# A change to a kernel

A Trainium2 kernel in raw Bass. Each change is traced through the code before it is run; then its result is given, and at the end why.

## The inputs

The reference program's inputs, by name, type and shape:

~~~text
x: float32 [6250, 128]
src: int32 [200000]
dst: int32 [200000]
edge_weight: float32 [200000]
L0_gnn_weight: float32 [3, 128, 128]
L0_gnn_w_ih: float32 [384, 128]
L0_gnn_w_hh: float32 [384, 128]
L0_gnn_b_ih: float32 [384]
L0_gnn_b_hh: float32 [384]
L1_gnn_W0: float32 [128, 128]
L1_gnn_b0: float32 [128]
L1_gnn_W1: float32 [128, 128]
L1_gnn_b1: float32 [128]
L1_gnn_W2: float32 [128, 128]
L1_gnn_b2: float32 [128]
~~~

## The kernel

This version passes the check below. Parts that the changes do not touch are left out, as marked.

~~~python
from contextlib import ExitStack
import concourse.bass as bass
from concourse import mybir
F32 = mybir.dt.float32
I32 = mybir.dt.int32
I16 = mybir.dt.int16
F16 = mybir.dt.float16
BF16 = mybir.dt.bfloat16
ALU = mybir.AluOpType
ACT = mybir.ActivationFunctionType
P = 128
N_NODES = 6250
N_EDGES = 200000
# ... lines 14 to 22 left out
TILES = -(-N_NODES // P)
NODES = TILES * P
# ... lines 25 to 27 left out
GW = NODES // GROUPS
SUB = GW // 4
PARTS = GW // SUB
STRIPS = NODES // SUB
WIDE = TILES + 1
ROW = TILES * SUB
# ... lines 34 to 44 left out
RUN_LENGTHS = [RUN, RUN, RUN, RUN // 2]
RUN_STARTS = [0, RUN, 2 * RUN, 3 * RUN]
RUNS = len(RUN_LENGTHS)
REST = RUN_PAIRS - (RUNS - 1) * P
assert 2 * REST == P
ROUNDS = sum(RUN_LENGTHS)
SPAN_PAIRS = 112
# ... lines 52 to 58 left out
WIN = 2
SLOTS = P
SHARE = SLOTS // WIN
OWN = SHARE - 1
LANES = SPAN_PAIRS
GATHERS = NODES // WIN // LANES
WINDOWS = GATHERS * LANES
FOREIGN = P
LEAP = 336
REACH = 416
LEAPS = -(-N_EDGES // LEAP)
# ... lines 70 to 87 stand in the diff
OUT_CHUNKS = [(0, 3), (3, PT)]
Y_BANKS = [6, 7, 6, 7, 0, 1, 6, 7, 2, 3, 2, 3, 4, 5]
EB = 125
BLOCKS = N_EDGES // EB
CHUNK = 4
CHUNKS = [(c, min(CHUNK, TILES - c)) for c in range(0, TILES, CHUNK)]
NC = len(CHUNKS)
SECOND_BANKS = [1, 2, 3, 5] * 3 + [1]
THIRD_BANKS = [6, 7] * 6 + [6]
def gnn_program(nc, x, src, dst, firsts, nodes, edges, edge_weight, gnn_w, w_ih, w_hh, b_ih, b_hh,
                W0, b0, W1, b1, W2, b2, out):
    ctx = ExitStack()
    with ctx:
        def sb(name, shape, dt=F32):
            return ctx.enter_context(nc.sbuf_tensor(name, shape, dt))
# ... lines 103 to 123 left out
        xT = sb("xT", [P, NODES])
        shared = sb("shared", [P, NODES + 6 * GW])
        resT = shared[:, 0:NODES]
        def gate_buffer(i):
            return shared[:, NODES + i * GW:NODES + (i + 1) * GW]
        Y = sb("Y", [P, TILES, P])
        ring_flat = sb("ring", [P, (WIN * STRIPS_PER_GATHER + 1) * ROW])[:, :]
        ident = sb("ident", [P, P])
# ... lines 132 to 141 stand in the diff
        wcur, w_abs, w_row = (late[:, i * P:(i + 1) * P] for i in range(3))
        bih = sb("bih", [P, 3])
        bhh = sb("bhh", [P, 3])
        brz = sb("brz", [P, 2])
# ... lines 146 to 168 left out
        leap_f = sb("leap_f", [LANES, 1])
        leap_i = sb("leap_i", [LANES, 2], I32)
        leap_start = sb("leap_start", [LANES, 2])
        steps_in = sb("steps_in", [LANES, WIN])
# ... lines 173 to 178 stand in the diff
        run_covered = sb("run_covered", [P, 1])
        own_i = sb("own_i", [LANES, WIN, GATHERS], I32)
        own_tile = sb("own_tile", [LANES, WIN, GATHERS], I32)
        own_row = sb("own_row", [LANES, WIN, GATHERS], I32)
        own_key = sb("own_key", [LANES, WIN, GATHERS + 1])
        own_lo = sb("own_lo", [LANES, WIN, GATHERS + 1])
        ones = sb("ones", [P, 1])
        flag = sb("flag", [1, 1], I32)
# ... lines 187 to 189 left out
        dst_c = sb("dst_c", [EB, 1], I32)
        earlier = sb("earlier", [EB, EB])
        thresholds = sb("thresholds", [EB, STRIPS - 1])
        row_id = sb("row_id", [EB, 1])
        w_sum = sb("w_sum", [EB, 1])
        count = sb("count", [EB, 1])
# ... lines 196 to 204 stand in the diff
            v = shared[0:EB, i * EB:i * EB + width]
            return v if dt == F32 else v.bitcast(dt)
        src_r, dst_r = fallback(0, I32), fallback(1, I32)
        w_r, same, both, junk = (fallback(i) for i in range(2, 6))
        tjunk = fallback(6, F32, STRIPS - 1)
        ps = ctx.enter_context(nc.psum_tensor("ps", [P, 8, 512], F32))
# ... lines 211 to 213 left out
        s_xin = sem("s_xin")
# ... lines 215 to 223 left out
        s_setp = sem("s_setp")
        s_warm = sem("s_warm")
        s_pad = sem("s_pad")
        s_xt = sem("s_xt")
# ... lines 228 to 232 left out
        s_mkept = sem("s_mkept")
        s_mat = sem("s_mat")
# ... lines 235 to 275 left out
        s_cov = sem("s_cov")
        s_found = sem("s_found")
        s_flag = sem("s_flag")
# ... lines 279 to 289 left out
        s_cola = sem("s_cola")
# ... lines 291 to 311 left out
        s_fgate = sem("s_fgate")
        s_frz = sem("s_frz")
        s_fgv = sem("s_fgv")
        s_fn = sem("s_fn")
        s_slab_h = [sem(f"s_slab_h{i}") for i in range(2 * HALVES)]
        s_used_h = sem("s_used_h")
        s_act = sem("s_act")
        s_mark_dve = sem("s_mark_dve")
        s_mark_pool = sem("s_mark_pool")
# ... lines 321 to 327 stand in the diff
        KEY_STEPS = 6
        INDEX_STEPS = 3
# ... lines 330 to 342 stand in the diff
        SC_FIRST = 11
        STAT = 2 * PT + 2
        STAT1_AT = [0, 8, 18]
        STAT1 = 18
        LAST_ACT = 5
        DENSE = GROUPS - 2
# ... lines 349 to 360 left out
        def slab(s):
            h0, h1 = SLAB_TILES[s]
            at = (s + SLABS // 2) % SLABS * PARTS * SH * SUB
            return ring_flat[:, at:at + PARTS * (h1 - h0) * SUB].rearrange("p (u h c) -> p u h c", u=PARTS, c=SUB)
        def counts_slab(r, s):
            return ring_flat[:, counts_at[r]:counts_at[r] + counts_size].bitcast(F16)\
# ... lines 367 to 377 stand in the diff
        run_nodes = run_nodes.bitcast(I16)
        near = near[0:LANES, :].bitcast(I16).rearrange("p (b e) -> p b e", b=2)
        hot_lo = hot_lo.bitcast(BF16).rearrange("p (b w x) -> p b w x", b=BUFS, w=BATCH)
        hot = hot.bitcast(BF16).rearrange("p (b w k x) -> p b w k x", b=BUFS, w=BATCH, k=KINDS)
# ... lines 382 to 396 left out
        def values(par, kind, k, width):
            v = columns[:, par, kind, k * BATCH:(k + 1) * BATCH, :].rearrange("p w (o t) -> p w o t", o=1)
            return v.to_broadcast([P, BATCH, width // 2, 2])
# ... lines 400 to 406 stand in the diff
            return edges_now[:, par, :, 1:2].rearrange("p e o -> p (e o)")
        def nodes_of(par, d):
            return edges_now[:, par, d * SHARE:d * SHARE + OWN, 2:3].bitcast(I16)[:, :, 0:1].rearrange("p e o -> p (e o)")
# ... lines 410 to 418 stand in the diff
            return v.rearrange("p (q j d) -> p q d j", d=WIN, j=UNIT)
        def by_unit(v):
            return v.rearrange("p (q j d) -> p q j d", d=WIN, j=UNIT)
        Y_high = y_flat[:, 0:NODES // 2].bitcast(F16).rearrange("p (t f) -> p t f", f=P)
# ... lines 423 to 428 left out
        def tile_cols(t, n=1):
            return slice(t * P, (t + n) * P)
        block = ctx.enter_context(nc.Block())
        @block.sync
        def _(sp):
            sp.dma_start(firsts_s[:, :], firsts.rearrange("(o b) -> o b", o=1).to_broadcast([LANES, LEAPS]))\
              .then_inc(s_first, 16)
            sp.dma_start(gru_raw[:, 0:3, :], w_ih.rearrange("(c p) f -> p c f", p=P)).then_inc(s_in, 16)
            sp.dma_start(gru_raw[:, 3:6, :], w_hh.rearrange("(c p) f -> p c f", p=P)).then_inc(s_in, 16)
            for k, w in enumerate((W0, W1, W2)):
                sp.dma_start(w_raw[:, k, :], w).then_inc(s_in, 16)
            sp.dma_start(gw[:, :, :], gnn_w.rearrange("l i o -> i l o")).then_inc(s_in, 16)
            sp.wait_ge(s_wsrc, 2 * 16 * WIN)
            sp.wait_ge(s_pad, 1)
            sp.dma_start(Y[:, 0:FULL, :], x[0:FULL * P, :].rearrange("(t p) f -> p t f", p=P)).then_inc(s_xin, 16)
            sp.dma_start(Y[0:TAIL, FULL, :], x[FULL * P:N_NODES, :]).then_inc(s_xin, 16)
# ... lines 445 to 771 left out
        def _(pe):
# ... lines 773 to 948 left out
            def flip_sums(p, banks):
# ... lines 950 to 958 left out
                for bank, (k0, k1) in zip(banks, PAIR_CHUNKS):
                    for k in range(k0, k1):
                        mm = pe.transpose(ps[:, bank, (k - k0) * P:(k - k0 + 1) * P], xT[:, tile_cols(PT * p + k)],
                                          ident[:, :])
                mm.then_inc(s_flip0, 1)
            def first_messages(lo, hi):
                for c in range(lo, hi):
                    p, part = divmod(c, 2)
                    k0, k1 = PAIR_CHUNKS[part]
                    bank = Y_BANKS[c]
# ... lines 969 to 980 left out
                    for k in range(k0, k1):
                        mm = pe.matmul(ps[:, bank, (k - k0) * P:(k - k0 + 1) * P], xT[:, tile_cols(PT * p + k)], wcur[:, :],
                                       start=True, stop=True)
                    mm.then_inc(s_yp1, 1)
            def messages(l):
                pe.wait_ge(s_norm0, START + TILES)
                for j, (c, n) in enumerate(CHUNKS):
# ... lines 988 to 990 left out
                    for k in range(n):
                        mm = pe.matmul(ps[:, 2 + j % 6, k * P:(k + 1) * P], xT[:, tile_cols(c + k)],
# ... lines 993 to 998 left out
            def halves_of_group(l, i, par, parts, fresh=False):
                for s in parts:
                    h0, h1 = HALF_TILES[s]
                    pe.wait_ge(s_slab_h[HALVES * par + s], 16 * (PAIRS * l + i + 1))
                    for h in range(h0, h1):
# ... lines 1004 to 1010 left out
                        for part in (Y_high, Y_low):
                            mm = pe.matmul(ps[:, par, 0:GW], part[:, h, :], counts_slab(par, s)[:, :, h - h0, :],
                                           start=(h == 0 and part is Y_high), stop=(h == TILES - 1 and part is Y_low))
                    mm.then_inc(s_used_h, 1)
# ... lines 1015 to 1017 left out
            def flip_out(p, c):
# ... lines 1019 to 1022 left out
                for k in range(k0, k1):
                    mm = pe.transpose(ps[:, 4 + c, (k - k0) * P:(k - k0 + 1) * P], xT[:, tile_cols(PT * p + k)], ident[:, :])
                mm.then_inc(s_flip1, 1)
            def count_layers():
# ... lines 1027 to 1044 left out
                for i in range(PAIRS):
# ... lines 1046 to 1050 left out
                        count_group(l, i, 1)
                    else:
                        pe.wait_ge(s_act, l * GROUPS + 2 * i + 2)
                        halves_of_group(l, i, 1, (0,))
# ... lines 1055 to 1061 stand in the diff
                                      ident[0:LANES, 0:LANES])
# ... lines 1063 to 1073 stand in the diff
                                rhs = hot[slots, buf, w, 1 + part, 0:TILES]
                                sums = sums[:, 1, :]
                            mm = pe.matmul(sums, hot_lo[slots, buf, w, :], rhs,
                                           start=(part == 0), stop=(part == WPARTS - 1))
                mm.then_inc(s_bmm, 1)
            def add_tiles(slot, lo, hi):
                for h in range(lo, hi):
                    mm = pe.matmul(ps[:, AGG_BANK, 0:SPAN], Y[:, h, :],
                                   strip_w[:, bass.ds(slot, 1), :, h, :].rearrange("p o b c -> p (o b) c"),
# ... lines 1083 to 1118 stand in the diff
                    if k == FIRST_BATCH:
                        pe.wait_ge(s_fev, t)
                        pe.wait_ge(s_bev, EV * UNITS * (1 + BATCHES * t))
                    if k >= FIRST_BATCH:
                        lo, hi = (TILES * (k + e - FIRST_BATCH) // (BATCHES - FIRST_BATCH) for e in range(2))
                        add_tiles(slot, lo, hi)
            pe.wait_ge(s_in, 16 * N_IN)
            for j in range(12):
                raw = (gru_raw, w_raw, gw)[max(0, j // 3 - 1)][:, j if j < 6 else j % 3, :]
# ... lines 1128 to 1144 stand in the diff
            build_span(1, 1, None)
            pe.wait_ge(s_xt, NC)
            with pe.Fori(0, GATHERS // 2 - 1) as i:
                with pe.Fori(0, 2) as slot:
# ... lines 1149 to 1161 stand in the diff
            with pe.If(fits):
                second_gru_layer()
                last_gru_layer()
                count_layers()
            with pe.Else():
                fused_gates(GATHERS - 1)
                pe.wait_ge(s_fgv, START + GV * GATHERS)
# ... lines 1169 to 1184 left out
                for j, (c, n) in enumerate(CHUNKS):
                    pe.wait_ge(s_norm, GROUPS + -(-(c + n) * P // GW))
                    if j >= 4:
                        pe.wait_ge(s_outa, j - 3)
                    for k in range(n):
                        mm = pe.transpose(ps[:, 4 + j % 4, k * P:(k + 1) * P], xT[:, tile_cols(c + k)], ident[:, :])
                    mm.then_inc(s_outp, 1)
        @block.scalar
        def _(act):
# ... lines 1194 to 1200 left out
            act.activation(warm[:, :], eps_t[:, :], ACT.Sigmoid).then_inc(s_warm, 1)
# ... lines 1202 to 1205 left out
            def evac_runs(layer, group):
                bank = group - DENSE
# ... lines 1208 to 1250 left out
            def layer_norm(which):
                with act.Fori(0, GROUPS) as g:
                    act.wait_ge(s_cent, AHEAD + which * GROUPS + g + 1)
                    act.activation(group(y_flat, g), group(xT, g), ACT.Square).then_inc(s_sq, 1)
                act.wait_ge(s_var, which + 1)
                act.activation(y_flat[:, 0:GW], ps[:, 2, 0:GW], ACT.Sqrt, bias=eps_t[:, 0:1]).then_inc(s_std, 1)
# ... lines 1257 to 1260 left out
            def keep_norm(p, banks):
                act.wait_ge(s_stat0, STAT * (p + 1))
                for bank, (k0, k1) in zip(banks, PAIR_CHUNKS):
                    for k in range(k0, k1):
                        act.activation(res_tile(PT * p + k), ps[:, bank, (k - k0) * P:(k - k0 + 1) * P], ACT.Identity,
                                       bias=shifts[:, k:k + 1], scale=scales[:, bass.ds(PT * p + k, 1)]).then_inc(s_norm0, 1)
            def first_highs(lo, hi):
                for c in range(lo, hi):
                    p, part = divmod(c, 2)
                    act.wait_ge(s_yp1, c + 1)
                    act.wait_ge(s_stat0, STAT * (p + 1))
                    k0, k1 = PAIR_CHUNKS[part]
                    for k in range(k0, k1):
                        t = PT * p + k
                        act.activation(Y_high[:, t, :], ps[:, Y_BANKS[c], (k - k0) * P:(k - k0 + 1) * P], ACT.Copy,
# ... lines 1276 to 1282 stand in the diff
                take_chunks(1, 4, EARLY, SECOND_BANKS)
                keep_rows(0, 0, EARLY)
                take_chunks(1, EARLY, NC, SECOND_BANKS)
                keep_rows(0, EARLY, NC)
# ... lines 1287 to 1395 left out
                finish(PAIRS - 1, 1, k_end=LAST_ACT)
            def take_columns(t):
                act.wait_ge(s_colp, t + 1)
                act.activation(transposed, ps[:, COLUMN_BANK, 0:ROWS * LANES].rearrange("p (k w) -> p k w", k=ROWS), ACT.Copy)\
# ... lines 1400 to 1425 stand in the diff
                        fused_evac(n_gates)
                    if k == TRANSPOSE_AT:
# ... lines 1428 to 1434 stand in the diff
                    b, part = divmod(k, STRIP_BATCHES)
                    if part == 0:
                        act.wait_ge(s_sh[b], 16 * (t + 1))
# ... lines 1438 to 1446 stand in the diff
                return ps[:, bank, lo * P:hi * P].rearrange("p (c f) -> p c f", f=P)
            act.wait_ge(s_wtp, 1)
            act.activation(ih_turned, ps[:, 0, 0:3 * P], ACT.Copy).then_inc(s_wt, 1)
            act.activation(gw_turned, tiles_of(2, 1, 4), ACT.Copy).then_inc(s_wt, 1)
# ... lines 1451 to 1457 stand in the diff
                else:
                    act.activation(wT[:, 0:3, :], tiles_of(bank, 0, 3), ACT.Copy).then_inc(s_me, 1)
            take_columns(0)
            act.wait_ge(s_me, N_LAYERS)
# ... lines 1462 to 1475 stand in the diff
            fits = act.value_load(flag[0:1, 0:1], min_val=0, max_val=1)
            with act.If(fits):
                second_gru_layer()
# ... lines 1479 to 1485 stand in the diff
                with act.Fori(0, GROUPS) as g:
                    act.wait_ge(s_norm, g + 1)
                    act.activation(group(resT, g), group(xT, g), ACT.Copy).then_inc(s_res, 1)
# ... lines 1489 to 1504 left out
        def _(dve):
            dve.memset(Y[:, FULL, :], 0.0).then_inc(s_pad, 1)
            def take_node_major(layer):
                for j, (c, n) in enumerate(CHUNKS):
                    dve.wait_ge(s_yp, NC * layer + j + 1)
                    dve.tensor_copy(Y[:, c:c + n, :], ps[:, 6 + j % 2, 0:n * P].rearrange("p (c f) -> p c f", f=P))\
                       .then_inc(s_ye, 1)
            def mix(n):
# ... lines 1513 to 1515 left out
                dve.scalar_tensor_tensor(out=t_t, in0=ps[:, 5, 0:GW], scalar=bhh[:, 2:3], in1=r_t,
                                         op0=ALU.add, op1=ALU.mult).then_inc(s_gv, 1)
                dve.wait_ge(s_gv, START + GV * n + 1)
                dve.scalar_tensor_tensor(out=t_t, in0=ps[:, 4, 0:GW], scalar=bih[:, 2:3], in1=t_t,
                                         op0=ALU.add, op1=ALU.add).then_inc(s_gv, 1)
            def blend(n, g):
                xg = xT[:, bass.ds(g * GW, GW)]
                dve.wait_ge(s_n, START + n + 1)
                dve.tensor_tensor(xg, xg, n_t, ALU.subtract).then_inc(s_gv, 1)
                dve.wait_ge(s_gv, START + GV * n + 3)
# ... lines 1526 to 1738 left out
            def count_leaps(g):
# ... lines 1740 to 1744 left out
                dve.tensor_scalar(counted[:, :], firsts_s[:, :], bases[:, 0, bass.ds(g, 1)], 0.0, ALU.is_lt, ALU.add,
                                  accum_out=n_leaps[:, :]).then_inc(s_leap, 1)
            def count_steps(g, buf, use):
# ... lines 1748 to 1751 left out
                for d in range(WIN):
                    if not isinstance(g, int) or g or d:
                        dve.wait_ge(s_steps, WIN * g + d)
                    dve.tensor_scalar(counted[:, 0:REACH], near[:, buf, :], bases[:, d, bass.ds(g, 1)], 0.0, ALU.is_lt,
                                      ALU.add, accum_out=steps_in[:, d:d + 1]).then_inc(s_steps, 1)
# ... lines 1757 to 1775 left out
            def first_own():
                dve.tensor_copy(stage(weights_now), weights_of(0)).then_inc(s_own, 1)
# ... lines 1778 to 1780 left out
            def first_columns():
# ... lines 1782 to 1788 left out
                dve.wait_ge(s_cola, 1)
# ... lines 1790 to 1792 left out
                for p in range(WPARTS):
                    part = columns[:, 0, 2 + p:3 + p, :, :]
                    col_step(dve.tensor_copy(part, twice(rest).to_broadcast([P, 1, LANES, 2])))
                    if p < WPARTS - 1:
# ... lines 1797 to 1820 stand in the diff
                    if k == KEYS_AT:
                        dve.wait_ge(s_colp, t + 1)
                        make_keys(t + 1, 1 - par)
# ... lines 1824 to 1833 left out
                    dve.wait_ge(s_bmm, UNITS * (n + 1))
                    dve.tensor_tensor(in_pairs(hot[:, buf, :, 0, :]), every_window(iota_key, WIDE),
                                      values(par, 0, k, WIDE), ALU.is_equal).then_inc(s_hot, 1)
                    dve.tensor_tensor(in_pairs(hot_lo[:, buf, :, :]), every_window(iota_lo, P),
                                      values(par, 1, k, P), ALU.is_equal).then_inc(s_hot, 1)
                    dve.wait_ge(s_hot, HOT * n + 1)
                    for part in range(WPARTS):
                        dve.tensor_tensor(in_pairs(hot[:, buf, :, 1 + part, :]), in_pairs(hot[:, buf, :, 0, :]),
                                          values(par, 2 + part, k, WIDE), ALU.mult).then_inc(s_hot, 1)
# ... lines 1843 to 1848 left out
            dve.tensor_scalar(own_row[:, :, :], own_i[:, :, :], P - 1, None, ALU.bitwise_and).then_inc(s_key, 1)
            dve.wait_ge(s_key, 2)
            dve.tensor_scalar(own_key[:, :, real], own_tile[:, :, :], float(-FOREIGN), None, ALU.add).then_inc(s_key, 1)
# ... lines 1852 to 1862 left out
            dve.tensor_tensor(brz[:, :], bih[:, 0:2], bhh[:, 0:2], ALU.add).then_inc(s_brz, 1)
# ... lines 1864 to 1870 left out
            for run in range(RUNS):
                dve.wait_ge(s_run[run], 16)
                for d in range(WIN):
                    if run or d:
                        dve.wait_ge(s_runs, WIN * run + d)
                    dve.tensor_scalar(run_marks[:, 0:RUN_LENGTHS[run]], run_nodes[:, run_cols(run)], run_base[:, d, run:run + 1],
                                      0.0, ALU.is_equal, ALU.add, accum_out=run_found[:, d, run:run + 1]).then_inc(s_runs, 1)
            dve.tensor_reduce(covered[:, 0:1], found[:, :, real], mybir.AxisListType.XY, ALU.add).then_inc(s_found, 1)
            dve.tensor_reduce(covered[:, 1:2], found[:, :, 0:GATHERS - RUN_SPANS], mybir.AxisListType.XY, ALU.add).then_inc(s_found, 1)
# ... lines 1880 to 1886 stand in the diff
            fused_blend(GATHERS - 1)
            dve.wait_ge(s_fgv, START + GV * GATHERS)
            dve.wait_ge(s_flag, 1)
            fits = dve.value_load(flag[0:1, 0:1], min_val=0, max_val=1)
            with dve.If(fits):
# ... lines 1892 to 1896 left out
                dve.wait_ge(s_gv, START + GV * GROUPS)
                last_gru_layer()
                count_layers()
            with dve.Else():
# ... lines 1901 to 1904 left out
                dve.memset(ring_flat[:, 0:ROW], 0.0).then_inc(s_zfill, 1)
                with dve.Fori(0, BLOCKS) as b:
# ... lines 1907 to 1909 left out
                    done = [0]
                    def step(ins):
                        done[0] += 1
# ... lines 1913 to 1919 stand in the diff
                    for other, acc in ((w_r, w_sum), (both, count), (earlier, n_before)):
                        step(dve.tensor_tensor_reduce(junk, both, other[:, :], 1.0, 0.0, ALU.mult, ALU.add,
# ... lines 1922 to 1928 stand in the diff
                                           accum_out=strip))
                    step(dve.scalar_tensor_tensor(out=major, in0=strip, scalar=float(P), in1=lo_i[:, :],
# ... lines 1931 to 1937 stand in the diff
                    step(dve.scalar_tensor_tensor(out=minor, in0=hi_i[:, :], scalar=float(SUB), in1=col,
                                                  op0=ALU.mult, op1=ALU.add))
                    step(dve.tensor_scalar(rep, n_before[:, :], 0.0, None, ALU.is_gt))
# ... lines 1941 to 1953 left out
                with dve.Fori(0, N_LAYERS) as l:
                    dve.wait_ge(s_evac, FREE + (N_LAYERS + l) * GROUPS)
                    dve.tensor_copy(wcur[:, :], wT[:, bass.ds(6 + l, 1), :].rearrange("p o f -> p (o f)")).then_inc(s_cur, 1)
                    dve.tensor_copy(bcur[:, :], bg[:, bass.ds(l, 1)]).then_inc(s_cur, 1)
# ... lines 1958 to 1982 left out
~~~

## The check

Each version is built for the chip and then run in the instruction-level simulator with its race detector on. The run must end, and the outputs must be finite and agree with the reference within bounds. A version can fail by a data race, a semaphore race, a deadlock, NaN or inf, wrong values, a read of memory that it has not written, or a refusal by the build. The simulator fills memory that was never written with NaN and refuses most reads of bytes that still belong to an earlier tile.

## Change 1, to the kernel above

~~~diff
--- before.py
+++ after.py
@@ -70,18 +70,23 @@
 LAST_LEAP = (N_EDGES - REACH) // LEAP
 assert LAST_LEAP * LEAP + REACH == N_EDGES and REACH >= LEAP + SHARE
 AHEAD_SPANS = 4
-BATCH = 8
+BATCH = 14
 BUFS = 2
-UNIT = 4
-UNITS = BATCH // UNIT
+UNIT = BATCH
+UNIT_WINDOWS = [(0, 5), (5, 10), (10, 14)]
+UNIT_BANKS = [0, 2, 5]
+UNITS = len(UNIT_WINDOWS)
 WPARTS = 3
 KINDS = 1 + WPARTS
 SPAN = WIN * LANES
 STRIP_BATCHES = SUB // WIN // BATCH
 STRIPS_PER_GATHER = SPAN // SUB
 BATCHES = STRIPS_PER_GATHER * STRIP_BATCHES
-GATES_AT = 1
+RZ_GATES_AT, IH_GATES_AT = 1, 2
 FIRST_BATCH = 1
+TURNS = {4: [(0, 4), (1, 7)], 5: [(2, 4)], 6: [(3, 4), (4, 7)], 7: [(5, 4), (6, 7)], 8: [(7, 7)], 9: [(8, 7)],
+         10: [(9, 7)], 11: [(10, 7)], 12: [(11, 7)], 14: [(12, 7)]}
+X_KEPT_AT = 15
 PAIRS = GROUPS // 2
 PT = TILES // PAIRS
 PAIR_CHUNKS = [(0, 4), (4, PT)]
@@ -132,10 +137,11 @@
         aggS = [gate_buffer(0), gate_buffer(1)]
         r_t, z_t, t_t, n_t = (gate_buffer(i) for i in range(2, 6))
         w_raw = sb("w_raw", [P, N_LAYERS, P])
-        gru_raw = shared[:, NODES:NODES + 6 * P].rearrange("p (k f) -> p k f", f=P)
-        gw_turned = shared[:, NODES + 6 * P:NODES + 9 * P].rearrange("p (k f) -> p k f", f=P)
-        ih_turned = shared[:, NODES + 9 * P:NODES + 12 * P]
-        m_later = shared[:, NODES + 12 * P:NODES + 18 * P].rearrange("p (l f) -> p l f", l=2)
+        gru_raw = ring_flat[:, 0:6 * P].rearrange("p (k f) -> p k f", f=P)
+        gw_turned = ring_flat[:, 6 * P:9 * P].rearrange("p (k f) -> p k f", f=P)
+        ih_turned = ring_flat[:, 9 * P:12 * P]
+        m_later = ring_flat[:, 12 * P:18 * P].rearrange("p (l f) -> p l f", l=2)
+        assert 18 * P <= ROW
         wT = sb("wT", [P, 9, P])
         gw = sb("gw", [P, N_LAYERS, P])
         late = sb("late", [P, 3 * P])
@@ -173,6 +179,7 @@
         take_now = sb("take_now", [LANES, WIN], I32)
         found = sb("found", [LANES, WIN, GATHERS + 1])
         covered = sb("covered", [LANES, 2])
+        weights_stage = sb("weights_stage", [LANES, SLOTS])
         run_base = sb("run_base", [P, WIN, RUNS])
         run_take = sb("run_take", [P, RUNS], I32)
         run_found = sb("run_found", [P, WIN, RUNS])
@@ -196,9 +203,8 @@
         n_before = sb("n_before", [EB, 1])
         lo_i = sb("lo_i", [EB, 1], I32)
         hi_i = sb("hi_i", [EB, 1], I32)
-        eighth_i = sb("eighth_i", [EB, 1], I32)
         odd_i = sb("odd_i", [EB, 1], I32)
-        scal = sb("scal", [EB, 8])
+        scal = sb("scal", [EB, 9])
         part_i = sb("part_i", [EB, 2], I32)
         cell = sb("cell", [EB, 1], I32)
         def fallback(i, dt=F32, width=EB):
@@ -321,7 +327,7 @@
         s_mark_pe = sem("s_mark_pe")
         GV = 5
         EV = 2
-        BV = 23
+        BV = 25
         N_IN = 15
         N_CONST = 16
         AHEAD = 2
@@ -330,13 +336,13 @@
         OWN_TILES = 4
         COL_STEPS = 2 * WPARTS
         HOT = 2 + WPARTS
-        KEYS_AT, STEPS_AT, LEAPS_AT = 2, 4, 10
-        TRANSPOSE_AT = 8
-        FETCH_AT = 6, 9
-        X_AT = 8
-        NEAR_AT = 12
+        KEYS_AT, STEPS_AT, LEAPS_AT = 2, 3, 5
+        TRANSPOSE_AT = 5
+        FETCH_AT = 3, 5
+        NEAR_AT = 7
         OWN_STEPS = 3
-        RZ_AT, MIX_AT, TANH_AT, BLEND_AT = 2, 5, 5, 8
+        RZ_AT, MIX_AT, TANH_AT, BLEND_AT = 1, 4, 4, 6
+        GATE_PARTS = 2
         START = 1
         FREE = 2
         SC = 8
@@ -367,11 +373,14 @@
                 .rearrange("p (s u h c) -> p s u h c", s=HALVES, u=PARTS, h=HH)[:, s]
         y_flat = Y[:, :, :].rearrange("p t f -> p (t f)")
         ROWS = 3
-        widths = [ROWS * LANES, 2 * (2 + WPARTS) * LANES, 5 * SLOTS, 2 * 3 * SLOTS, BUFS * BATCH * P // 2,
-                  BUFS * BATCH * KINDS * WIDE // 2, 2 * REACH // 2, ROUNDS // 2]
+        FUSED_TILES = 5
+        widths = [ROWS * LANES, 2 * (2 + WPARTS) * LANES, 4 * SLOTS, 2 * 3 * SLOTS, BUFS * BATCH * P // 2,
+                  BUFS * BATCH * KINDS * WIDE // 2, 2 * REACH // 2, FUSED_TILES * SPAN]
         starts_at = [sum(widths[:i]) for i in range(len(widths) + 1)]
-        assert starts_at[-1] <= NODES
-        transposed, columns, stages, edges_now, hot_lo, hot, near, run_nodes = (shared[:, starts_at[i]:starts_at[i + 1]] for i in range(8))
+        assert starts_at[-1] <= NODES + 6 * GW
+        transposed, columns, stages, edges_now, hot_lo, hot, near, fused = (shared[:, starts_at[i]:starts_at[i + 1]] for i in range(8))
+        agg_span, r_span, z_span, t_span, n_span = (fused[:, i * SPAN:(i + 1) * SPAN] for i in range(FUSED_TILES))
+        run_nodes = gw.rearrange("p l f -> p (l f)")[:, 0:ROUNDS // 2]
         transposed = transposed.rearrange("p (k w) -> p k w", k=ROWS)
         columns = columns.bitcast(BF16).rearrange("p (b k w t) -> p b k w t", b=2, k=2 + WPARTS, t=2)
         edges_now = edges_now[0:LANES, :].rearrange("p (b e k) -> p b e k", b=2, k=3)
@@ -400,7 +409,7 @@
         def every_window(iota, width):
             return iota[:, :].rearrange("p (o x t) -> p o x t", o=1, t=2).to_broadcast([P, BATCH, width // 2, 2])
         def stage(i, dt=F32):
-            v = stages[0:LANES, i * SLOTS:(i + 1) * SLOTS]
+            v = weights_stage[:, :] if i == weights_now else stages[0:LANES, i * SLOTS:(i + 1) * SLOTS]
             return v if dt == F32 else v.bitcast(dt)
         key_now, lo_now, int_now, hits, weights_now = range(5)
         def weights_of(par):
@@ -410,9 +419,10 @@
         def sources_of(par):
             return edges_now[:, par, :, 0:1].rearrange("p e o -> p (e o)").bitcast(I32)
         def psum_unit(a):
-            return ps[:, 2 * a:2 * a + 2, 0:2 * TILES * UNIT].rearrange("p d (k j h) -> p d k j h", k=2, j=UNIT)
-        AGG_BANK, COLUMN_BANK, RZ_BANK, IH_BANK = 4, 5, 6, 7
-        agg_span = aggS[0][:, 0:SPAN]
+            w0, w1 = UNIT_WINDOWS[a]
+            return ps[:, UNIT_BANKS[a]:UNIT_BANKS[a] + WIN, 0:2 * TILES * (w1 - w0)]\
+                .rearrange("p d (k j h) -> p d k j h", k=2, j=w1 - w0)
+        AGG_BANK, COLUMN_BANK, GATE_BANK, COVER_BANK, END_RZ_BANK = 4, 7, 7, 5, 6
         def natural(v):
             return v.rearrange("p (q d j) -> p q j d", d=WIN, j=UNIT)
         def in_units(v):
@@ -1055,7 +1065,9 @@
                         flip_out(i, 0)
                         halves_of_group(l, i, 1, (1,))
                         flip_out(i, 1)
-            def slots_to_partitions(t):
+            def slots_to_partitions(t, n_gates=None):
+                if n_gates is not None:
+                    pe.wait_ge(s_fgv, START + GV * n_gates + 2)
                 pe.wait_ge(s_own, OWN_STEPS * (t + 1))
                 for kind, v in enumerate((key_now, lo_now, weights_now)):
                     mm = pe.transpose(ps[:, COLUMN_BANK, kind * LANES:(kind + 1) * LANES], stage(v),
@@ -1063,11 +1075,12 @@
                 mm.then_inc(s_colp, 1)
             def build_unit(n, buf, a):
                 pe.wait_ge(s_bev, EV * (UNITS * n + a + 1))
-                for w in range(a * UNIT, (a + 1) * UNIT):
+                w0, w1 = UNIT_WINDOWS[a]
+                for w in range(w0, w1):
                     for part in range(WPARTS):
                         for d in range(WIN):
                             slots = slice(d * SHARE, (d + 1) * SHARE)
-                            sums = psum_unit(a)[:, d, :, w % UNIT, :]
+                            sums = psum_unit(a)[:, d, :, w - w0, :]
                             if part == 0:
                                 rhs = hot[slots, buf, w, 0:2, 0:TILES]
                             else:
@@ -1083,36 +1096,51 @@
                                    start=(h == 0), stop=(h == TILES - 1))
                     if h == TILES - 1:
                         mm.then_inc(s_fagg, 1)
-            def fused_gates(n):
+            def fused_rz(n, bank):
                 xg = xT[:, bass.ds(n * SPAN, SPAN)]
                 pe.wait_ge(s_fev, START + n + 1)
                 pe.wait_ge(s_frz, START + 2 * n)
                 pe.wait_ge(s_fgv, START + GV * n)
                 for c in range(2):
-                    half = ps[:, RZ_BANK, c * SPAN:(c + 1) * SPAN]
+                    half = ps[:, bank, c * SPAN:(c + 1) * SPAN]
                     pe.matmul(half, wT[:, c, :], agg_span, start=True, stop=False)
-                    pe.matmul(half, wT[:, 3 + c, :], xg, start=False, stop=True)
-                pe.matmul(ps[:, IH_BANK, 0:SPAN], wT[:, 2, :], agg_span, start=True, stop=True)
-                pe.matmul(ps[:, IH_BANK, SPAN:2 * SPAN], wT[:, 5, :], xg, start=True, stop=True).then_inc(s_fgate, 1)
-            def turn_inputs(j):
-                c, n = CHUNKS[j]
-                if j == 0:
-                    pe.wait_ge(s_xin, 32)
-                if j >= 2:
-                    pe.wait_ge(s_xt, j - 1)
-                for h in range(c, c + n):
-                    mm = pe.transpose(ps[:, 6 + j % 2, (h - c) * P:(h - c + 1) * P], Y[:, h, :], ident[:, :])
-                mm.then_inc(s_setp, 1)
+                    mm = pe.matmul(half, wT[:, 3 + c, :], xg, start=False, stop=True)
+                mm.then_inc(s_fgate, 1)
+            def fused_ih(n, bank):
+                xg = xT[:, bass.ds(n * SPAN, SPAN)]
+                pe.matmul(ps[:, bank, 0:SPAN], wT[:, 2, :], agg_span, start=True, stop=True)
+                pe.matmul(ps[:, bank, SPAN:2 * SPAN], wT[:, 5, :], xg, start=True, stop=True).then_inc(s_fgate, 1)
+            def fused_gates(n):
+                fused_rz(n, END_RZ_BANK)
+                fused_ih(n, GATE_BANK)
+            def turn_inputs(n):
+                for j, bank in TURNS.get(n, []):
+                    if j == 0:
+                        pe.wait_ge(s_xin, 32)
+                    users = [i for turned in TURNS.values() for i, other in turned if other == bank and i < j]
+                    if users:
+                        pe.wait_ge(s_xt, users[-1] + 1)
+                    c, w = CHUNKS[j]
+                    for h in range(c, c + w):
+                        mm = pe.transpose(ps[:, bank, (h - c) * P:(h - c + 1) * P], Y[:, h, :], ident[:, :])
+                    mm.then_inc(s_setp, 1)
             def build_span(t, slot, n_gates):
                 pe.wait_ge(s_cola, t + 1)
                 for k in range(BATCHES):
                     n = BATCHES * t + k
-                    if isinstance(t, int) and n - X_AT < NC:
-                        turn_inputs(n - X_AT)
                     if k == TRANSPOSE_AT:
-                        slots_to_partitions(t + 1)
-                    if k == GATES_AT and n_gates is not None:
-                        fused_gates(n_gates)
+                        if isinstance(t, int):
+                            pe.wait_ge(s_xt, NC - 1)
+                        slots_to_partitions(t + 1, n_gates)
+                    if isinstance(t, int):
+                        if k == TRANSPOSE_AT + 1:
+                            pe.wait_ge(s_cola, t + 2)
+                        turn_inputs(n)
+                    if k == RZ_GATES_AT and n_gates is not None:
+                        fused_rz(n_gates, GATE_BANK)
+                    if k == IH_GATES_AT and n_gates is not None:
+                        pe.wait_ge(s_frz, START + 2 * n_gates + 2)
+                        fused_ih(n_gates, GATE_BANK)
                     pe.wait_ge(s_hot, HOT * (n + 1))
                     for a in range(UNITS):
                         build_unit(n, k % BUFS, a)
@@ -1128,17 +1156,19 @@
                 mm = pe.transpose(ps[:, j // 4, (j % 4) * P:(j % 4 + 1) * P], raw, ident[:, :])
             mm.then_inc(s_wtp, 1)
             pe.wait_ge(s_wt, 2)
-            for l, bank in enumerate((3, 6, 7)):
+            for l, bank in enumerate((3, 5, 6)):
                 pe.matmul(ps[:, bank, 0:3 * P], gw_turned[:, l, :], ih_turned, start=True, stop=True).then_inc(s_mp, 1)
             slots_to_partitions(0)
             pe.wait_ge(s_wt, 5)
             pe.wait_ge(s_me, N_LAYERS)
             pe.wait_ge(s_cola, 1)
             for k in range(BATCHES):
-                if k >= X_AT:
-                    turn_inputs(k - X_AT)
                 if k == TRANSPOSE_AT:
+                    pe.wait_ge(s_xt, 2)
                     slots_to_partitions(1)
+                if k == TRANSPOSE_AT + 1:
+                    pe.wait_ge(s_cola, 2)
+                turn_inputs(k)
                 pe.wait_ge(s_hot, HOT * (k + 1))
                 for a in range(UNITS):
                     build_unit(k, k % BUFS, a)
@@ -1149,13 +1179,13 @@
                     build_span(2 * i + slot + 2, slot, 2 * i + slot)
             pe.wait_ge(s_fev, GATHERS)
             pe.wait_ge(s_bev, EV * UNITS * (1 + BATCHES * GATHERS))
+            pe.wait_ge(s_cola, GATHERS + 1)
             add_tiles(0, 0, SH)
             fused_gates(GATHERS - 2)
-            pe.wait_ge(s_cola, GATHERS + 1)
             pe.wait_ge(s_found, 3)
-            pe.matmul(ps[0:1, COLUMN_BANK, 0:1], covered[:, 0:1], ones[0:LANES, :], start=True, stop=False)
-            pe.matmul(ps[0:1, COLUMN_BANK, 0:1], covered[:, 1:2], ones[0:LANES, :], start=False, stop=False)
-            pe.matmul(ps[0:1, COLUMN_BANK, 0:1], run_covered[:, :], ones[:, :], start=False, stop=True).then_inc(s_cov, 1)
+            pe.matmul(ps[0:1, COVER_BANK, 0:1], covered[:, 0:1], ones[0:LANES, :], start=True, stop=False)
+            pe.matmul(ps[0:1, COVER_BANK, 0:1], covered[:, 1:2], ones[0:LANES, :], start=False, stop=False)
+            pe.matmul(ps[0:1, COVER_BANK, 0:1], run_covered[:, :], ones[:, :], start=False, stop=True).then_inc(s_cov, 1)
             add_tiles(0, SH, TILES)
             pe.wait_ge(s_flag, 1)
             fits = pe.value_load(flag[0:1, 0:1], min_val=0, max_val=1)
@@ -1276,7 +1306,7 @@
                                        scale=scales[:, t:t + 1]).then_inc(s_yh, 1)
             def second_gru_layer():
                 take_chunks(1, 0, 3, SECOND_BANKS)
-                fused_sigmoids(GATHERS - 1)
+                fused_sigmoids(GATHERS - 1, END_RZ_BANK)
                 take_matrix(1)
                 take_chunks(1, 3, 4, SECOND_BANKS)
                 fused_tanh(GATHERS - 1)
@@ -1400,26 +1430,25 @@
                    .then_inc(s_cola, 1)
             def fused_evac(n):
                 act.wait_ge(s_fagg, n + 1)
-                act.wait_ge(s_fgate, START + n)
+                act.wait_ge(s_fgate, START + GATE_PARTS * n)
                 act.activation(by_unit(agg_span), natural(ps[:, AGG_BANK, 0:SPAN]), ACT.Copy).then_inc(s_fev, 1)
-            def fused_sigmoids(n):
-                act.wait_ge(s_fgate, START + n + 1)
+            def fused_sigmoids(n, bank):
+                act.wait_ge(s_fgate, START + GATE_PARTS * n + 1)
                 act.wait_ge(s_fgv, START + GV * n)
-                for c, to in enumerate((r_t, z_t)):
-                    act.activation(to[:, 0:SPAN], ps[:, RZ_BANK, c * SPAN:(c + 1) * SPAN], ACT.Sigmoid,
+                for c, to in enumerate((r_span, z_span)):
+                    act.activation(to, ps[:, bank, c * SPAN:(c + 1) * SPAN], ACT.Sigmoid,
                                    bias=brz[:, c:c + 1]).then_inc(s_frz, 1)
             def fused_tanh(n):
                 act.wait_ge(s_fgv, START + GV * n + 2)
-                act.activation(n_t[:, 0:SPAN], t_t[:, 0:SPAN], ACT.Tanh).then_inc(s_fn, 1)
+                act.activation(n_span, t_span, ACT.Tanh).then_inc(s_fn, 1)
             def evac_span(t, par, use, n_gates):
                 for k in range(BATCHES):
                     if isinstance(t, int):
-                        j = BATCHES * t + k - X_AT
-                        if 0 <= j < NC:
+                        for j, bank in TURNS.get(BATCHES * t + k, []):
                             c, n = CHUNKS[j]
                             act.wait_ge(s_setp, j + 1)
-                            act.activation(xT[:, tile_cols(c, n)], ps[:, 6 + j % 2, 0:n * P], ACT.Copy).then_inc(s_xt, 1)
-                        if j == NC:
+                            act.activation(xT[:, tile_cols(c, n)], ps[:, bank, 0:n * P], ACT.Copy).then_inc(s_xt, 1)
+                        if BATCHES * t + k == X_KEPT_AT:
                             act.wait_ge(s_xt, NC)
                             act.dma_start(x_keep, xT[:, :]).then_inc(s_keep, 16)
                     if n_gates is not None and k == 0:
@@ -1428,7 +1457,7 @@
                         act.wait_ge(s_colv, COL_STEPS * (t + 1))
                         take_columns(t + 1)
                     if n_gates is not None and k == RZ_AT:
-                        fused_sigmoids(n_gates)
+                        fused_sigmoids(n_gates, GATE_BANK)
                     if n_gates is not None and k == TANH_AT:
                         fused_tanh(n_gates)
                     n = BATCHES * t + k
@@ -1438,9 +1467,9 @@
                         act.wait_ge(s_sw[STRIPS_PER_GATHER * par + b], 16 * PIECES * (use + 1))
                     for a in range(UNITS):
                         act.wait_ge(s_bmm, UNITS * (BUFS + n) + a + 1)
-                        c0 = (part * UNITS + a) * UNIT * WIN
+                        c0, (w0, w1) = part * UNIT * WIN, UNIT_WINDOWS[a]
                         for kind, strip in enumerate((strip_h[:, b, :, :], strip_w[:, 1 - par, b, :, :])):
-                            act.activation(strip[:, :, c0:c0 + UNIT * WIN].rearrange("p h (d j) -> p d h j", d=WIN),
+                            act.activation(strip[:, :, c0:c0 + UNIT * WIN].rearrange("p h (d j) -> p d h j", d=WIN)[:, :, :, w0:w1],
                                            psum_unit(a)[:, :, kind, :, :].rearrange("p d j h -> p d h j"), ACT.Copy)\
                                .then_inc(s_bev, 1)
             def tiles_of(bank, lo, hi):
@@ -1451,7 +1480,7 @@
             act.activation(wT[:, 3:4, :], tiles_of(0, 3, 4), ACT.Copy).then_inc(s_wt, 1)
             act.activation(wT[:, 4:8, :], tiles_of(1, 0, 4), ACT.Copy).then_inc(s_wt, 1)
             act.activation(wT[:, 8:9, :], tiles_of(2, 0, 1), ACT.Copy).then_inc(s_wt, 1)
-            for l, bank in enumerate((3, 6, 7)):
+            for l, bank in enumerate((3, 5, 6)):
                 act.wait_ge(s_mp, l + 1)
                 if l:
                     act.activation(m_later[:, l - 1, :], ps[:, bank, 0:3 * P], ACT.Copy).then_inc(s_me, 1)
@@ -1462,14 +1491,14 @@
             act.dma_start(m_keep[0], wT[:, 0:3, :].rearrange("p c f -> p (c f)")).then_inc(s_mkept, 16)
             act.dma_start(m_keep[1:N_LAYERS].rearrange("l p f -> p l f"), m_later).then_inc(s_mkept, 16)
             evac_span(0, 0, 0, None)
+            act.wait_ge(s_mkept, 32)
             evac_span(1, 1, 0, None)
             act.wait_ge(s_brz, 1)
-            act.wait_ge(s_mkept, 32)
             with act.Fori(0, GATHERS // 2 - 1) as i:
                 for par in range(2):
                     evac_span(2 * i + 2 + par, par, i + 1, 2 * i + par)
             fused_evac(GATHERS - 2)
-            fused_sigmoids(GATHERS - 2)
+            fused_sigmoids(GATHERS - 2, END_RZ_BANK)
             fused_tanh(GATHERS - 2)
             fused_evac(GATHERS - 1)
             act.wait_ge(s_flag, 1)
@@ -1479,7 +1508,7 @@
                 last_gru_layer()
                 count_layers()
             with act.Else():
-                fused_sigmoids(GATHERS - 1)
+                fused_sigmoids(GATHERS - 1, END_RZ_BANK)
                 fused_tanh(GATHERS - 1)
                 gru_layers(0, N_LAYERS)
                 layer_norm(0)
@@ -1797,24 +1826,24 @@
                         col_step(dve.tensor_tensor(twice(rest), twice(rest), part[:, :, :, 0:1], ALU.subtract))
                 assert made[0] == COL_STEPS
             def fused_mix(n):
-                r, t = r_t[:, 0:SPAN], t_t[:, 0:SPAN]
-                dve.wait_ge(s_fgate, START + n + 1)
+                r, t = r_span, t_span
+                dve.wait_ge(s_fgate, START + GATE_PARTS * n + 2)
                 dve.wait_ge(s_fn, START + n)
                 dve.wait_ge(s_frz, START + 2 * n + 1)
-                dve.scalar_tensor_tensor(out=t, in0=ps[:, IH_BANK, SPAN:2 * SPAN], scalar=bhh[:, 2:3], in1=r,
+                dve.scalar_tensor_tensor(out=t, in0=ps[:, GATE_BANK, SPAN:2 * SPAN], scalar=bhh[:, 2:3], in1=r,
                                          op0=ALU.add, op1=ALU.mult).then_inc(s_fgv, 1)
                 dve.wait_ge(s_fgv, START + GV * n + 1)
-                dve.scalar_tensor_tensor(out=t, in0=ps[:, IH_BANK, 0:SPAN], scalar=bih[:, 2:3], in1=t,
+                dve.scalar_tensor_tensor(out=t, in0=ps[:, GATE_BANK, 0:SPAN], scalar=bih[:, 2:3], in1=t,
                                          op0=ALU.add, op1=ALU.add).then_inc(s_fgv, 1)
             def fused_blend(n):
                 xg = xT[:, bass.ds(n * SPAN, SPAN)]
                 dve.wait_ge(s_fn, START + n + 1)
-                dve.tensor_tensor(xg, xg, n_t[:, 0:SPAN], ALU.subtract).then_inc(s_fgv, 1)
+                dve.tensor_tensor(xg, xg, n_span, ALU.subtract).then_inc(s_fgv, 1)
                 dve.wait_ge(s_fgv, START + GV * n + 3)
                 dve.wait_ge(s_frz, START + 2 * n + 2)
-                dve.tensor_tensor(xg, xg, z_t[:, 0:SPAN], ALU.mult).then_inc(s_fgv, 1)
+                dve.tensor_tensor(xg, xg, z_span, ALU.mult).then_inc(s_fgv, 1)
                 dve.wait_ge(s_fgv, START + GV * n + 4)
-                dve.tensor_tensor(xg, xg, n_t[:, 0:SPAN], ALU.add).then_inc(s_fgv, 1)
+                dve.tensor_tensor(xg, xg, n_span, ALU.add).then_inc(s_fgv, 1)
             def hot_span(t, par, use, n_gates):
                 dve.wait_ge(s_colv, COL_STEPS * (t + 1))
                 for k in range(BATCHES):
@@ -1880,7 +1909,7 @@
             dve.wait_ge(s_runs, WIN * RUNS)
             dve.tensor_reduce(run_covered[:, :], run_found[:, :, :], mybir.AxisListType.XY, ALU.add).then_inc(s_found, 1)
             dve.wait_ge(s_cov, 1)
-            dve.tensor_scalar(flag[:, :], ps[0:1, COLUMN_BANK, 0:1], float(2 * N_EDGES), None, ALU.is_equal).then_inc(s_flag, 1)
+            dve.tensor_scalar(flag[:, :], ps[0:1, COVER_BANK, 0:1], float(2 * N_EDGES), None, ALU.is_equal).then_inc(s_flag, 1)
             fused_mix(GATHERS - 2)
             fused_blend(GATHERS - 2)
             fused_mix(GATHERS - 1)
@@ -1913,7 +1942,7 @@
                         ins.then_inc(s_bv, 1)
                         if done[0] < BV:
                             dve.wait_ge(s_bv, START + BV * b + done[0])
-                    strip, major, minor, col, rep, keep, m1, m2 = (scal[:, i:i + 1] for i in range(8))
+                    strip, major, minor, col, rep, keep, m1, m2, turn = (scal[:, i:i + 1] for i in range(9))
                     step(dve.tensor_scalar(same, src_r[:, :], src_c[:, 0:1], None, ALU.is_equal))
                     step(dve.scalar_tensor_tensor(out=both, in0=dst_r[:, :], scalar=dst_c[:, 0:1], in1=same,
                                                   op0=ALU.is_equal, op1=ALU.mult))
@@ -1922,7 +1951,6 @@
                                                       acc[:, :]))
                     step(dve.tensor_scalar(lo_i[:, :], src_c[:, :], P - 1, None, ALU.bitwise_and))
                     step(dve.tensor_scalar(hi_i[:, :], src_c[:, :], 7, None, ALU.logical_shift_right))
-                    step(dve.tensor_scalar(eighth_i[:, :], dst_c[:, :], WIN * UNIT - 1, None, ALU.bitwise_and))
                     step(dve.tensor_scalar(odd_i[:, :], dst_c[:, :], WIN - 1, None, ALU.bitwise_and))
                     step(dve.tensor_scalar(m1, dst_c[:, :], 1.0, None, ALU.mult))
                     step(dve.tensor_scalar(tjunk, thresholds[:, :], m1, 0.0, ALU.is_le, ALU.add,
@@ -1931,7 +1959,12 @@
                                                   op0=ALU.mult, op1=ALU.add))
                     step(dve.scalar_tensor_tensor(out=col, in0=strip, scalar=float(-SUB), in1=dst_c[:, :],
                                                   op0=ALU.mult, op1=ALU.add))
-                    step(dve.scalar_tensor_tensor(out=col, in0=eighth_i[:, :], scalar=-0.5, in1=col,
+                    step(dve.tensor_scalar(m1, col, float(SUB // (WIN * UNIT)), None, ALU.mult))
+                    step(dve.tensor_scalar(tjunk, thresholds[:, :], m1, 0.0, ALU.is_le, ALU.add,
+                                           accum_out=turn))
+                    step(dve.scalar_tensor_tensor(out=turn, in0=turn, scalar=float(-WIN * UNIT), in1=col,
+                                                  op0=ALU.mult, op1=ALU.add))
+                    step(dve.scalar_tensor_tensor(out=col, in0=turn, scalar=-0.5, in1=col,
                                                   op0=ALU.mult, op1=ALU.add))
                     step(dve.scalar_tensor_tensor(out=col, in0=odd_i[:, :], scalar=UNIT - 0.5, in1=col,
                                                   op0=ALU.mult, op1=ALU.add))
~~~

### Trace

**Step 1. Hunks in order.**
1. BATCH 8→14, UNIT 14, three units of 5, 5, 4 windows on banks 0, 2, 5. Gates split in two. TURNS gives batch and bank for each input turn. X_KEPT_AT is 15.
2. gru_raw, gw_turned, ih_turned and m_later move from the shared gate area to ring_flat.
3. weights_stage [LANES, SLOTS] is new. eighth_i is removed, scal has 9 columns, BV is 25.
4. The *_AT constants shrink. GATE_PARTS is 2.
5. shared is recut: stages 4 wide, larger hot buffers, a `fused` block. run_nodes moves into gw.
6. psum_unit, bank names, agg_span.
7. PE: slots_to_partitions, build_unit, fused_rz/fused_ih, turn_inputs, build_span, setup banks, first span, tail.
8. ACT: gate waits, turns, evac slices, setup banks, s_mkept moved earlier, end bank.
9. DVE: fused_mix and fused_blend on the spans, cover bank, fallback column arithmetic.

**Step 2. Sizes.** TILES=49 and NODES=6272. GROUPS is unprinted; 14 fits the 14 entries of Y_BANKS, giving GW=448, SUB=112, ROW=5488, GATHERS=28 and SPAN=224. STRIP_BATCHES = 112/2/14 = 4 and BATCHES = 8. Widest PSUM unit: 2·49·5 = 490 of 512 fp32 in a bank. The units take banks 0-1, 2-3, 5-6, leaving 4 and 7. The Trainium skill's PSUM page bounds a matmul output to one bank, and each output is 98 columns or fewer.

**Step 3. The cut of shared.** 336+1120+512+768+1792+2800+416+1120 = 8864, and 6272+2688 = 8960. It fits. hot is 4528..7328, near ..7744, fused ..8864. These overlay the gate buffers from 6272. Do later layers overwrite live fused spans? aggS ends at 7168, below fused. ACT reads t_span in fused_tanh before its later gate work, and DVE does fused_blend(27) and waits `s_fgv, START + GV * GATHERS` before its branch. Hot's last reader, PE, is finished under `s_bev >= EV*UNITS*(1+BATCHES*GATHERS)`.

**Step 4. Unit counting.** build_unit(n,a) waits s_bev ≥ 2(3n+a+1). With an initial credit of 6, that is the evacuation of batch n−1 unit a. hot for n waits s_bmm ≥ 3(n+1), hence build n−2 with two buffers. The initial credits are in left-out lines. ACT writes columns c0..c0+28, cut `(d j)`, slice w0:w1; the PSUM side is [P,2,49,w1−w0]. Both shapes are equal and the three slices cover 0..14.

**Step 5. Setup banks.** Weight transposes fill 0, 1, 2; the M products fill 3, 5, 6; slots_to_partitions(0) fills 7. Before any unit PE waits s_wt 5, s_me 3 and s_cola 1. All seven banks have been read.

**Step 6. Turns, first span.** n=4: chunk 0 to bank 4 after s_xin 32; chunk 1 to bank 7, whose columns were taken under s_cola 1. n=5: s_xt ≥2 frees bank 7, the slot transposes go there, and chunk 2 to bank 4 waits s_xt 1. n=6: s_cola 2 frees 7; chunk 3 waits s_xt 3, chunk 4 waits 2. n=7: chunks 5 and 6 wait 4 and 5. ACT evacuates chunks before batch k and takes columns after chunk 2 at k=5. Could PE at k=6 block ACT at k=5? ACT there needs setp 3, colp 2 and build 5, all issued before PE's wait.

**Step 7. Turns, second span.** n=8: chunk 7 waits s_xt 7. n=9..12 wait 8..11. n=13 waits s_xt 12, then the slots go to bank 7; n=14 waits s_cola 3, then chunk 12. Chunk 13 does not exist; NC=13. ACT keeps x at n=15 under s_xt 13. Does add_tiles at n=9 hit a live chunk in bank 4? It waits s_bev ≥54, all of span 0, and ACT read chunk 5 before batch 7. It is free.

**Step 8. Bank 7 in the steady loop, t=2, n_gates=0.** k=1: fused_rz waits s_fev 2, s_frz 1, s_fgv 1; build_span waited s_cola 3. ACT fused_evac(0) follows chunk 12. k=2: PE waits s_frz 3, both sigmoids having read, then fused_ih. DVE mixes at k=4 after s_fgate START+2. k=5: PE waits s_fgv START+2, both mix reads, then the slots. The middle trip t=14, n=12 has the same form: fgate START+26, fgv START+62. Cycle? DVE at k=4 needs PE at k=2, which needs hot 1 and ACT's sigmoids at k=1. ACT tanh at k=4 needs that mix, and blend at k=6 needs that tanh. No wait points forward beyond what can be produced.

**Step 9. Tail.** s_cola 29 and all s_bev come before fused_gates(26), so banks 5, 6, 7 are free. rz goes to 6 and ih to 7; fused_rz also waits s_fgv START+130, blend 25. Cover sums go to 5, read by DVE before s_flag. Sigmoids 26 and 27 name END_RZ_BANK. s_fgate counts are START+54 for mix 26 and START+56 for mix 27.

**Step 10. Ring as setup scratch.** m_later ends at 2304, under ROW. ACT starts its m_keep DMA, then evac_span(0) writes strip_w slot 1 and strip_h; evac_span(1) writes slot 0 after s_mkept 32. The strip views are left out. f32 weights in four rows and f16 counts in the fifth fill the ring exactly. If weights come first, the scratch lies only in slot 0, and the moved wait covers it. The printed lines do not fix that order.

**Step 11. run_nodes in gw.** The old cut had 6272−5904 = 368 floats or fewer for it; gw has 384. gw is written by the SP load and read by PE before s_wtp. The run loads and their waits are left out. A load issued before those transposes would race; DVE reads the runs only after its main loop. `gw.rearrange` is called on the handle rather than on a slice.

**Step 12. Weights stage.** first_own writes `stage(weights_now)` before slots_to_partitions(0), which waits s_own. The same function resolves both sides, and the shape is 112×128. It adds 512 bytes per partition. The total cannot be formed.

**Step 13. Fallback columns.** For col = 28q+2j+d, m1 = 4·col. If the thresholds are multiples of SUB, as their use for the strip implies, turn = floor(4·col/112) = q. Then turn becomes 2j+d, and col − (2j+d)/2 + 13.5d = 28q+j+14d. This matches `(q d j)`. Steps: one removed and three added, 23→25. scal index 8 exists.

**Step 14. Remaining AT values.** All lie below 8. STEPS 3 precedes LEAPS 5 and NEAR 7, and the first fetch at 3 precedes the turn at 4, as 6 preceded 8. Pool's use of FETCH_AT is left out. DVE can run to k=5 while PE stands at n=4, so a trigger there is still reached.

**Step 15. Weighing.** No printed line yields a fault. The riskiest printed reuse is bank 7 for gates and columns, closed by `pe.wait_ge(s_fgv, START + GV * n_gates + 2)`. What stays open is the unseen order of the run loads against the gw transposes, and the ring layout; a race there would be the first failure. The forecast is a pass.

Verdict before the run: it passes the check (chance of passing: 66 in 100).

### Result

The version failed with a data race.

~~~text
RaceCondition: Single-core race (core 0)
WRITE(wT) without proper synchronization with prior op READ(wT) which is PE instruction #20521, but this WRITE is only synchronized with PE instructions through #20520. The current op is SDMA packets on HWDGE queue of Activation (qActDynamicHW) engines 0,1,2,3,4,5,6,7,8,9,10,11,12,13,14,15 (#12 on engine 0).
Prior Instruction I-7305 :  PE Matmult out=[dt.float32@ps_set+3584:[[4096, 128], [1, 224]]] in=[dt.float32@shared_set+7744:[[8960, 128], [1, 224]], dt.float32@wT_set+256:[[1152, 128], [1, 128]]] start_tensor_calc=True stop_tensor_calc=True tile_size=(128, 128) tile_position=(0, 0) 
Current Instruction I-12868 : ACT DMACopy out=[dt.float32@wT_set:[[1152, 128], [1, 384]]] in=[dt.float32@m_keep_set+49152:[[384, 128], [1, 384]]] queue=qActDynamicHW mode=Copy oob_is_err=True cce_op=AluOpType.bypass single_packet=False ant_dge_precooked=True  update:S[s_mat]+=16
~~~

## Trying a fix

The current op is the ACT queue's DMA of 384 fp32 per partition from m_keep (offset 49152, matrix 1) into wT[:, 0:3, :]. The prior op, PE #20521, reads wT+256, which is wT[:, 2, :], and writes ps+3584, bank 7: the first matmul of fused_ih(GATHERS - 1, GATE_BANK). ACT is ordered only through #20520, the end of fused_rz. The change gives each half its own s_fgate increment, and fused_sigmoids now waits for START + GATE_PARTS * n + 1, the first. Before, one increment after all gate matmuls also covered take_matrix(1), which follows in second_gru_layer. The repair must make ACT wait for the second half before that DMA. In the span loop the sigmoids cannot wait for it: fused_ih waits for them. The other branch reaches fused_tanh, whose s_fgv count follows the full gates.

~~~diff
--- before.py
+++ after.py
@@ -1308,4 +1308,5 @@
                 take_chunks(1, 0, 3, SECOND_BANKS)
                 fused_sigmoids(GATHERS - 1, END_RZ_BANK)
+                act.wait_ge(s_fgate, START + GATE_PARTS * GATHERS)
                 take_matrix(1)
                 take_chunks(1, 3, 4, SECOND_BANKS)
~~~

START + GATE_PARTS * GATHERS equals START + 2 * 27 + 2, the increment on the last matmul of fused_ih(27), and the same count fused_mix(27) awaits. It therefore orders both reads of agg_span and wT[:, 2, :] before the DMA. At the end fused_gates runs fused_ih without waiting for the sigmoids, so no cycle arises. No memory or semaphore is added. The remaining risk is a later fault in the recut gate buffers or the unprinted layer code. Chance of passing: 84 in 100.

The patched version failed with a data race.

~~~text
RaceCondition: Single-core race (core 0)
WRITE(shared) without proper synchronization with prior op WRITE(shared) that updates s_near0 to 256, but this WRITE only waited on s_near0 >= 240. The prior op is SDMA packets on SWDGE queue 0 (qPoolDynamic) engines 0,1,2,3,4,5,6,7,8,9,10,11,12,13,14,15 (#102 on engine 0).
Prior Instruction I-1508 :  PL DMACopy out=[dt.int16@shared_set+14656:[[17920, 112], [1, 416]]] in=[dt.int16@in_nodes_set:[[1, 200000], [1, 1]], dt.int32@leap_i_set:[[2, 112], [1, 1]], R[Pool_last_index_1506]] queue=qPoolDynamic mode=Copy oob_is_err=True cce_op=AluOpType.bypass single_packet=False ant_dge_precooked=False  update:S[s_near0]+=16
[cut]
~~~

### A second try, on top of the first

The first fault is gone; another that it hid now shows. The prior op is Pool's load of int16 columns 14656 to 15071 of shared, fp32 7328 to 7535: buffer 0 of near under the new widths. It raises s_near0 to 256, its 16th load, while the writer had seen 240. The message is cut, so the writer is unnamed; likely it is ACT's first whole-group sigmoid into r_t, 7168 to 7615, and the 16th load a prefetch that no counted step reads. The old widths kept near at 5488 to 5903, inside resT and under no gate buffer; the larger hot buffers of the recut pushed it to 7328. Buffer 1 lies under r_t and z_t too. near must return below NODES. Placing it before hot does that; a wait would need unprinted semaphore names and counts.

~~~diff
--- before.py
+++ after.py
@@ -376,8 +376,8 @@
         FUSED_TILES = 5
         widths = [ROWS * LANES, 2 * (2 + WPARTS) * LANES, 4 * SLOTS, 2 * 3 * SLOTS, BUFS * BATCH * P // 2,
-                  BUFS * BATCH * KINDS * WIDE // 2, 2 * REACH // 2, FUSED_TILES * SPAN]
+                  2 * REACH // 2, BUFS * BATCH * KINDS * WIDE // 2, FUSED_TILES * SPAN]
         starts_at = [sum(widths[:i]) for i in range(len(widths) + 1)]
         assert starts_at[-1] <= NODES + 6 * GW
-        transposed, columns, stages, edges_now, hot_lo, hot, near, fused = (shared[:, starts_at[i]:starts_at[i + 1]] for i in range(8))
+        transposed, columns, stages, edges_now, hot_lo, near, hot, fused = (shared[:, starts_at[i]:starts_at[i + 1]] for i in range(8))
         agg_span, r_span, z_span, t_span, n_span = (fused[:, i * SPAN:(i + 1) * SPAN] for i in range(FUSED_TILES))
         run_nodes = gw.rearrange("p l f -> p (l f)")[:, 0:ROUNDS // 2]
~~~

near becomes 4528 to 4943, hot 4944 to 7743, and fused and the total of 8864 stay. The gate buffers then cover only hot and fused, whose accesses finish before ACT's later gates. hot already lay under them. The risk is that unprinted code orders resT writes after the surplus loads only at near's old tiles, or that another hidden fault follows; the edge buffers, also in resT, suggest a wait for the whole area. Chance of passing: 76 in 100.

The patched version passed the check.

The pass confirms both patches together, not each alone, and nothing ran on a chip. They cure both faults: the wait supplies the missing order, and `near` leaves the gate area. No part of the change is given up. The writer and the surplus prefetch were guesses at left-out lines, as is what orders writes of `resT` after those loads. "near must return below NODES" is too strong: a completion wait covering both buffers would also do.

## Why change 1 failed

Two rules decide the case. A write must be ordered after every earlier read of its bytes. It must also be ordered after the earlier writes of them, even where nobody reads what they left, as with a surplus load. Both come from the messages. The Trainium skill's overview agrees that engines synchronise only through semaphores, and its DMA page says that only the full increment shows that a DMA's data has landed.

Before the change, the single `s_fgate` increment sat on the last matmul of `fused_gates`, so the sigmoids' wait covered every gate read of wT. `near` lay below NODES, where no gate buffer reaches. What orders later writes of that area after the loads is left out.

On a chip both overwrites are just as unordered. A DMA's first-byte latency, about 0.6 µs on ACT's queue, may often hide the first, but orders nothing.

The trace in hindsight. Step 9 went wrong. It noted "Sigmoids 26 and 27 name END_RZ_BANK" and recounted `s_fgate` only for the mixes. It never asked what ACT did next under the weaker count, though the printed context had `take_matrix(1)` right after the sigmoids. That the sigmoids' wait had moved from the end of the gates to their middle was visible in the diff.

Step 3 was the second miss. It placed `near` just below 7744 and gave the end of aggS, but asked only whether live fused spans are overwritten and when `hot` was last read. It never set `near` against `r_t` and `z_t`, which cover 7168 to 8063, nor asked whether its last loads had landed. The second run shows the race there. The overlap could be computed from printed lines; that a load is still outstanding could only be suspected.

Step 15's "No printed line yields a fault" was false: the sigmoids' weaker count, with `take_matrix(1)` right after it, already gave the first one away. The step offered races in the run loads and the ring layout; neither message names them, and its closing wait guards bank 7, neither wT nor `near`.

To carry over. When one completion increment is split into two and a consumer moves to the earlier one, list everything that engine, or a DMA it issues, overwrites afterwards, and check that each read of those bytes that comes after the earlier increment, weights included, is still ordered before the overwrite. When a buffer is recut, check every buffer that now overlays it, and make sure that its last loads have landed before the overlay is written, even those that nobody reads.
